# A change to a kernel

A Trainium2 kernel in raw Bass for eight cores. Each change is traced through the code before it is run; then its result is given, and at the end why.

## The inputs

The reference program's inputs, by name, type and shape, before any split over the cores:

~~~text
L0_attn_x: float32 [4, 2048, 256]
L0_attn_mask: bool [512, 512]
L0_attn_Wq: float32 [256, 256]
L0_attn_bq: float32 [256]
L0_attn_Wk: float32 [256, 256]
L0_attn_bk: float32 [256]
L0_attn_Wv: float32 [256, 256]
L0_attn_bv: float32 [256]
L0_attn_Wo: float32 [256, 256]
L0_attn_bo: float32 [256]
L0_ffn_w_gate: float32 [704, 256]
L0_ffn_w_up: float32 [704, 256]
L0_ffn_w_down: float32 [256, 704]
L0_c: float32 [4, 256]
L0_wmod: float32 [256, 1536]
~~~

## The kernel

This version passes the check below. Parts that the changes do not touch are left out, as marked.

~~~python
from contextlib import ExitStack
import concourse.bass as bass
from concourse import mybir
ALU = mybir.AluOpType
ACT = mybir.ActivationFunctionType
F32 = mybir.dt.float32
F32R = mybir.dt.float32r
AX_X = mybir.AxisListType.X
CORES = 8
P = 128
D = 256
COLUMNS = 17
DC = D // P
HEADS, DH = 16, 16
HPC = HEADS // DC
RG = 4
RW = P // RG
SETS = HEADS // RG
VE = DH + 1
FF = 704
FC = (FF + P - 1) // P
FL = FF - (FC - 1) * P
BLK = 16
SEQ = 2048
PAST = SEQ // 2 // P
OWN = SEQ // 2 // P
TILES = PAST + OWN
GT = 4
GW = GT * P
GROUPS = TILES // GT
LN_EPS = 1e-5
ATT_EPS = 1e-6
SIX = 1.0 / 6.0
TINY = 1e-12
ROUND_K = float(2 ** 22 - 4)
ROUND_C = float(2 ** 22 + 4)
TIE = 1.0 + 2.0 ** -22
HALF = FF // 2
UNITS = FC + 2 * DC
FFN_SLOT = TILES
FFN_LEAD = 4
GAIN_SLOT = 5
LAST_SLOT = FFN_SLOT + OWN + 3
SCALE_IN, DIVIDE_IN, ROUND_IN, FINISH_IN = ({k + lag: [k] for k in range(FC)} for lag in range(-1, 3))
# ... lines 45 to 47 left out
ABS_IN = dict(ROUND_IN)
WEIGHT_JOBS_IN = {4: [("gu", 0, 0, 0)], 5: [("gu", 0, 1, 0), ("gu", 0, 0, 1)], 6: [("gu", 0, 1, 1)], 7: [("gu", 1, 0, 0)],
                  8: [("gu", 1, 1, 0)], 9: [("gu", 1, 0, 1), ("gu", 1, 1, 1)], 11: [("wd", 0)], 13: [("wd", 1)], 14: [("wd", 2)]}
STATS_IN, NORM_IN = {0: 2, 1: 3}, {3: 2, 6: 3}
WARM_UP = 18
WEIGHT_JOBS = [job for s in sorted(WEIGHT_JOBS_IN) for job in WEIGHT_JOBS_IN[s]]
GU_JOBS = sum(job[0] == "gu" for job in WEIGHT_JOBS)
WD_JOBS = len(WEIGHT_JOBS) - GU_JOBS
def blocks(ap):
    return ap.rearrange("p (n b) -> p n b", b=BLK)
def per_block(ap, n):
    return ap.unsqueeze(2).broadcast_to([ap.shape[0], n, BLK])
def is_own(t):
    return PAST <= t < TILES
NO_JOBS = [[], [], [], []]
def front_jobs(s):
    g = s // GT + 1
    if g >= GROUPS:
        return None, NO_JOBS
    jobs = [[], [], ["xT0", "xT1"], []], [["q0"], [], ["q1", "k0"], ["k1"]], [["v0"], [], ["v1", "kt0"], ["kt1"]]
    return g, {1: jobs[0], 2: jobs[1] if g * GT >= PAST else NO_JOBS, 3: jobs[2] if g * GT >= PAST else NO_JOBS}.get(s % GT, NO_JOBS)
def work_banks():
    bank, turn = {}, 0
# ... lines 71 to 89 left out
def adaln_block(nc, x_first, x_own, columns, kv_bias, rows_in, wqkvT, woT_in, w_gate, w_up, w_down, wmod, out):
    x_tiles = (x_first.rearrange("(s p) d -> p s d", p=P), x_own.rearrange("(s p) d -> p s d", p=P))
    out_tiles = out.rearrange("(s p) d -> p s d", p=P)
    JOBS, BANK = work_banks()
    with ExitStack() as ctx:
        prep = ExitStack()
        def sb(name, shape, dtype=F32, stack=ctx):
            return stack.enter_context(nc.sbuf_tensor(name, shape, dtype))
        def sem(name):
            return ctx.enter_context(nc.semaphore(name))
        X = sb("X", [P, OWN, D])
# ... lines 101 to 104 left out
        ident = sb("ident", [P, P])
# ... lines 106 to 121 left out
        hqTH, hqTL = (sb(n, [P, 2, FC, P], F32R) for n in ("hqTH", "hqTL"))
# ... lines 123 to 150 left out
        qs = sb("qs", [P, 2 * D], stack=prep)
        gu_whole = sb("gu_whole", [P, FF], stack=prep)
        gsign, gabs = sb("gsign", [P, D], stack=prep), sb("gabs", [P, D], stack=prep)
        amax, sclr, rcp, nsc = (sb(n, [P, UNITS, 2 * D // BLK], stack=prep) for n in ("amax", "sclr", "rcp", "nsc"))
        prep.close()
        NX, NH = D // BLK, FF // BLK
        FA = FC // 2
        ha, h, hv = sb("f_ha", [P, 2, FC * P]), sb("f_h", [P, 2, FF]), sb("f_hv", [P, 2, FF])
        hs = sb("f_hs", [P, FF])
        f_xn, xc, h2 = sb("f_xn", [P, 2, D]), sb("f_xc", [P, 2, D]), sb("f_h2", [P, 4, D])
        xv, xa, xs, xq = sb("f_xv", [P, 2, D]), sb("f_xa", [P, 2, D]), sb("f_xs", [P, D]), sb("f_xq", [P, 2, D])
        xqTH, xqTL = (sb(n, [P, 2, DC, P], F32R) for n in ("f_xqTH", "f_xqTL"))
        xmax, xsc, xnsc, xr = (sb(n, [P, 4, NX]) for n in ("f_xmax", "f_xsc", "f_xnsc", "f_xr"))
        y_sb = sb("f_y_sb", [P, D])
        hmax, hsc, hnsc, hr = (sb(n, [P, 4, NH]) for n in ("f_hmax", "f_hsc", "f_hnsc", "f_hr"))
        banks = ctx.enter_context(nc.psum_tensor("banks", [P, 8, 512], F32))
        score = banks[:, 0:4].rearrange("p b (h n) -> p b h n", n=P)
        numT = banks[:, 4, :].rearrange("p (j n) -> p j n", j=SETS)
        numer = banks[:, 4, :].rearrange("p (h e) -> p h e", e=RW)
        state_sum = banks[:, 5, 0:HEADS * VE].rearrange("p (c h e) -> p c h e", c=DC, e=VE)
        gu_ps = [banks[:, 3 * p:3 * p + 3].rearrange("p b n -> p (b n)") for p in range(2)]
        xT_ps = [banks[:, 3 * p, 0:D].rearrange("p (c n) -> p c n", c=DC) for p in range(2)]
        hTb_ps = [banks[:, 3 * p + 1, 0:(FC - FA) * P] for p in range(2)]
        hTa_ps, y_ps = banks[:, 6, 0:FA * P], banks[:, 7, 0:D]
        in_x = [sem(f"in_x{g}") for g in range(GROUPS)]
        in_small, in_bias, in_rows, in_kv, in_q, in_wo, in_d = (
            sem(n) for n in ("in_small", "in_bias", "in_rows", "in_kv", "in_q", "in_wo", "in_d"))
        in_gu = [sem("in_gate"), sem("in_up")]
        in_mod = [sem(f"in_mod{j}") for j in range(2)]
        names = """consts zeroed silu_ready bqk_ready onecol_ready mod_full mod_ready kvb_ready
            kvbH_ready kvb_step kvb_parts_ready gain_full gain_step gain_ready rows_full rows_ready gabo_step gabo_ready
            wo_ready absmax_ready scale_ready nsc_ready rcp_ready v_ready a_ready s_ready q_ready wq_ready
            weights_full weightsH_ready guL_ready wdL_ready""".split()
        W = {n: sem("w_" + n) for n in names}
        names = """bn_ready stats_ready ve_ready rstd_ready nmr_ready xn_ready xT_ready hT_ready
            kvproj_ready vpast_ready kpast_ready qk_ready negative_ready exp_ready phi_ready q_one_ready
            v_full vext_ready kt_ready ktok_ready score_ready maskA_ready copyB_ready maskB_ready
            padded numT_ready numTsb_ready numer_ready den_ready rden_ready merged_ready kv_ready state_ready mT_ready mergedT_ready y_ready xg_ready
            x1_ready bn1_ready mv1_ready var1_ready rstd1_ready nmr1_ready""".split()
        S = {n: sem("att_" + n) for n in names}
        names = """xn xc h2 xmax xsc xnsc xr xv xa xs xqn xq xT xTH xTL gu sg h hmax hsc hnsc hr hv ha hs hqn hq hTa hTb
            hqTHa hqTHb hqTLa hqTLb y ysb out last_out pad""".split()
        F = {n: sem("f_" + n + "_ready") for n in names}
        stored = sem("stored")
        def after(engine, semaphore, count):
            if count > 0:
                engine.wait_ge(semaphore, count)
        units = [raw_gu[:, 2 * u:2 * u + 2, :].rearrange("p j d -> p (j d)") for u in range(FC)]
        units += [raw_d[:, r, HALF * n:HALF * n + HALF] for n in range(2) for r in range(DC)]
        width = [u.shape[1] for u in units]
        def weight_parts(job):
            if job[0] == "wd":
                k = 2 * job[1]
                if k + 2 < FC:
                    return "wd", [(P, 0, k), (P, D, k + 1)]
                return "wd", [(P, 0, k), (FL, D, k + 1)]
            _, m, kc, part = job
            w = 512 if part == 0 else FF - 512
            return "gu", (kc, m * FF + 512 * part, w)
        def last_of_part(n):
            return max([m + 1 for m in range(n) if WEIGHT_JOBS[m][3] == WEIGHT_JOBS[n][3]], default=0)
        def phi_of(t):
            return phiT[:, (t // GT) % 2, :, (t % GT) * P:(t % GT + 1) * P]
        def work(*job):
            return banks[:, BANK[job], :]
        def x_of(t):
            return X[:, t - PAST, :] if t >= PAST else x_past[:, t, :]
        QK = ("q0", "q1", "k0", "k1")
        def pieces(T):
            return ((0, FA * P), (FA * P, FF)) if T in (0, OWN - 1) else ((0, FF),)
        def made(T, piece=None):
            if T < 0:
                return 0
            return sum(len(pieces(t)) for t in range(T)) + (len(pieces(T)) if piece is None else piece + 1)
        block = ctx.enter_context(nc.Block())
        @block.sync
        def _(sp):
            def load_x(g):
                half, at = divmod(GT * g, PAST)
                target = (x_past, X)[half]
                sp.dma_start(target[:, at:at + GT, :], x_tiles[half][:, at:at + GT, :]).then_inc(in_x[g], 16)
            def load_gu(m, w):
                sp.dma_start(raw_gu[:, FC * m:FC * m + FC - 1, :],
                             w[0:(FC - 1) * P, :].rearrange("(j p) d -> p j d", p=P)).then_inc(in_gu[m], 16)
                sp.dma_start(raw_gu[0:FL, FC * m + FC - 1, :], w[(FC - 1) * P:FF, :]).then_inc(in_gu[m], 16)
            load_x(0)
            sp.dma_start(wmod_sb[:, :, 0:2 * D], wmod[:, 0:2 * D].rearrange("(j p) d -> p j d", p=P)).then_inc(in_mod[0], 16)
            sp.dma_start(wqkv[:, :, D:3 * D], wqkvT[:, D:3 * D].rearrange("(j p) d -> p j d", p=P)).then_inc(in_kv, 16)
            load_x(1)
            load_gu(0, w_gate)
            load_x(2)
            load_x(3)
            sp.dma_start(wmod_sb[:, :, 2 * D:6 * D], wmod[:, 2 * D:6 * D].rearrange("(j p) d -> p j d", p=P)).then_inc(in_mod[1], 16)
            load_gu(1, w_up)
            sp.dma_start(wqkv[:, :, 0:D], wqkvT[:, 0:D].rearrange("(j p) d -> p j d", p=P)).then_inc(in_q, 16)
            sp.dma_start(rows_sb[:].rearrange("p a d -> p (a d)"), rows_in).then_inc(in_rows, 16)
            sp.dma_start(wo_raw[:, :, :], woT_in.rearrange("(j p) d -> p j d", p=P)).then_inc(in_wo, 16)
            sp.dma_start(raw_d[:, :, :], w_down.rearrange("(j p) d -> p j d", p=P)).then_inc(in_d, 16)
            for T in range(OWN):
                if T < OWN - 1:
                    sp.wait_ge(F["out"], T + 1)
                else:
                    sp.wait_ge(F["last_out"], 1)
                sp.dma_start(out_tiles[:, T, :], X[:, T, :]).then_inc(stored, 16)
            sp.wait_ge(stored, 16 * OWN)
        @block.gpsimd
        def _(pool):
            def constants():
                for m in range(2):
                    nc.gpsimd.memset(raw_gu[FL:P, FC * m + FC - 1, :], 0.0).then_inc(W["zeroed"], 1)
                pool.wait_ge(W["zeroed"], 2)
                nc.gpsimd.memset(ident[:], 0.0).then_inc(W["consts"], 1)
                nc.gpsimd.memset(causal[:], 1.0).then_inc(W["consts"], 1)
                nc.gpsimd.memset(mhalf[:], -0.5).then_inc(W["consts"], 1)
# ... lines 265 to 272 left out
            def front_rstd(g):
                pool.wait_ge(S["ve_ready"], g + 1)
                nc.gpsimd.tensor_tensor(rstd[:, g], var_eps[:, g], mhalf[:], ALU.pow).then_inc(S["rstd_ready"], 1)
            def fp4_divide(k):
                n = width[k] // BLK
                pool.wait_ge(W["rcp_ready"], k + 1)
                after(pool, W["q_ready"], k - 1)
                nc.gpsimd.tensor_tensor(blocks(qv[:, k % 2, 0:width[k]]), blocks(units[k]),
                                        per_block(rcp[:, k, 0:n], n), ALU.mult).then_inc(W["v_ready"], 1)
# ... lines 282 to 295 left out
            def weights_low(job):
                n = WEIGHT_JOBS.index(job)
                kc, lo, w = weight_parts(job)[1]
                pool.wait_ge(W["weightsH_ready"], n + 1)
                nc.gpsimd.tensor_tensor(guL[:, kc, lo:lo + w], gu_whole[:, lo % FF:lo % FF + w], guH[:, kc, lo:lo + w],
                                        ALU.subtract).then_inc(W["guL_ready"], 1)
            def output_weights():
                pool.wait_ge(in_wo, 16)
                pool.wait_ge(in_rows, 16)
                pool.wait_ge(W["gabo_step"], 3)
                nc.gpsimd.tensor_tensor(woT[:], wo_raw[:], ga_row[:].unsqueeze(1).broadcast_to([P, DC, D]),
                                        ALU.mult).then_inc(W["wo_ready"], 1)
                nc.gpsimd.tensor_tensor(gabo[:], bo_row, ga_row[:], ALU.mult).then_inc(W["gabo_ready"], 1)
            def attention(s):
                if is_own(s):
                    u = s - PAST
                    b = sT[:, u % 2, HPC:HEADS]
                    pool.wait_ge(S["copyB_ready"], u + 1)
                    nc.gpsimd.affine_select(out=b, in_=b, compare_op=ALU.is_ge, fill=0.0, base=0,
                                            pattern=[[0, HPC], [1, P]], channel_multiplier=-1).then_inc(S["maskB_ready"], 1)
                if is_own(s - 3) and (s - 3) % 2:
                    n, two = (s - 3 - PAST) // 2 + 1, slice(s - 4 - PAST, s - 2 - PAST)
                    pool.wait_ge(S["var1_ready"], n)
                    nc.gpsimd.tensor_tensor(rstd1[:, two], var_eps1[:], mhalf[:, 0:2], ALU.pow).then_inc(S["rstd1_ready"], 1)
            def feed_forward(T):
                def there(ahead):
                    return 0 <= T + ahead < OWN
                if there(-3) and T - 3 < OWN - 1:
                    pool.wait_ge(F["ysb"], T - 2)
                    nc.gpsimd.tensor_tensor(X[:, T - 3, :], y_sb[:], X[:, T - 3, :], ALU.add).then_inc(F["out"], 1)
                if there(2):
                    x, t = T % 2, (T + 2) % 4
                    nc.gpsimd.tensor_scalar(xnsc[:, t, :], xmax[:, t, :], -SIX, -TINY, ALU.mult, ALU.min).then_inc(F["xnsc"], 1)
                    pool.wait_ge(F["xqn"], T + 3)
                    after(pool, F["xT"], T + 1)
                    pool.wait_ge(F["xnsc"], T + 3)
                    nc.gpsimd.tensor_tensor(blocks(xq[:, x, :]), blocks(xa[:, x, :]), per_block(xnsc[:, t, :], NX),
                                            ALU.mult).then_inc(F["xq"], 1)
                if there(3):
                    u, w = (T + 3) % 4, (T + 3) % 2
                    pool.wait_ge(F["xr"], T + 4)
                    after(pool, F["xs"], T + 2)
                    nc.gpsimd.tensor_tensor(blocks(xv[:, w, :]), blocks(h2[:, u, :]), per_block(xr[:, u, :], NX),
                                            ALU.mult).then_inc(F["xv"], 1)
                if there(-1):
                    p, t = (T - 1) % 2, (T - 1) % 4
                    if T == 1:
                        nc.gpsimd.memset(ha[:, :, FF:FC * P], 0.0).then_inc(F["pad"], 1)
                    nc.gpsimd.tensor_scalar(hnsc[:, t, :], hmax[:, t, :], -SIX, -TINY, ALU.mult, ALU.min).then_inc(F["hnsc"], 1)
                    pool.wait_ge(F["hnsc"], T)
                    for n, (lo, hi) in enumerate(pieces(T - 1)):
                        pool.wait_ge(F["hqn"], made(T - 1, n))
                        nc.gpsimd.tensor_tensor(blocks(ha[:, p, lo:hi]), blocks(ha[:, p, lo:hi]),
                                                per_block(hnsc[:, t, lo // BLK:hi // BLK], (hi - lo) // BLK),
                                                ALU.mult).then_inc(F["hq"], 1)
                if there(4):
                    x = T % 2
                    pool.wait_ge(F["xn"], T + 5)
                    nc.gpsimd.tensor_tensor(xc[:, x, :], f_xn[:, x, :], cb_row[:], ALU.mult).then_inc(F["xc"], 1)
                    pool.wait_ge(F["xc"], T + 5)
                    nc.gpsimd.tensor_tensor(h2[:, T % 4, :], xc[:, x, :], sb_row[:], ALU.add).then_inc(F["h2"], 1)
                if there(0):
                    for n, (lo, hi) in enumerate(pieces(T)):
                        pool.wait_ge(F["hr"], made(T, n))
                        after(pool, F["hs"], made(T - 2))
                        nc.gpsimd.tensor_tensor(blocks(hv[:, T % 2, lo:hi]), blocks(h[:, T % 2, lo:hi]),
                                                per_block(hr[:, T % 4, lo // BLK:hi // BLK], (hi - lo) // BLK),
                                                ALU.mult).then_inc(F["hv"], 1)
            constants()
            front_rstd(0)
            front_rstd(1)
            for s in range(-1, LAST_SLOT):
# ... lines 368 to 380 left out
                if is_own(s - 1):
                    pool.wait_ge(S["xn_ready"], (s - 1) // GT * GT + GT)
                    pool.wait_ge(W["gabo_ready"], 1)
                    nc.gpsimd.tensor_tensor(x_of(s - 1), x_of(s - 1), gabo[:], ALU.add).then_inc(S["xg_ready"], 1)
                if s >= FFN_SLOT - FFN_LEAD:
                    if s == FFN_SLOT - FFN_LEAD:
# ... lines 387 to 393 left out
        def _(act):
            def loads():
                act.dma_start(small[:], columns).then_inc(in_small, 16)
                act.dma_start(brow[:], kv_bias).then_inc(in_bias, 16)
            def condition():
                act.wait_ge(in_small, 16)
                nc.scalar.activation(siluT[:], cT, ACT.Silu).then_inc(W["silu_ready"], 1)
                nc.scalar.activation(silu_rep[:], cT.unsqueeze(2).broadcast_to([P, DC, P]), ACT.Silu).then_inc(W["silu_ready"], 1)
            def biases_high():
                act.wait_ge(W["kvb_ready"], 1)
                act.wait_ge(W["consts"], 5)
                nc.scalar.activation(kvbH[:], brow[:], ACT.Copy)
                nc.scalar.activation(onesR[:], ones[:], ACT.Copy).then_inc(W["kvbH_ready"], 1)
            def rows(n):
                act.wait_ge(W["rows_full"], n + 1)
                b = work("rows", n)
                if n == 0:
                    nc.scalar.activation(ga_row[:], b[:, 0:D], ACT.Copy)
                    nc.scalar.activation(sb_row[:], b[:, D:2 * D], ACT.Copy).then_inc(W["rows_ready"], 1)
                else:
                    nc.scalar.activation(cb_row[:], b[:, 0:D], ACT.Copy, bias=1.0).then_inc(W["rows_ready"], 1)
            def fp4_abs(k):
                act.wait_ge(W["v_ready"], k + 1)
                after(act, W["wq_ready"], k - 1)
                nc.scalar.activation(qa[:, k % 2, 0:width[k]], qv[:, k % 2, 0:width[k]], ACT.Abs,
                                     scale=ROUND_K).then_inc(W["a_ready"], 1)
# ... lines 420 to 433 left out
            def norm(g):
                act.wait_ge(S["nmr_ready"], g)
                act.wait_ge(in_x[g], 16)
                after(act, S["xT_ready"], 2 * g)
                for k in range(GT):
                    nc.scalar.activation(xn[:, k, :], x_of(GT * g + k), ACT.Identity, scale=rstd[:, g, k:k + 1],
                                         bias=nmr[:, g, k:k + 1]).then_inc(S["xn_ready"], 1)
            def modulate(g, ch):
                act.wait_ge(S["xT_ready"], 2 * g + ch + 1)
                if g == 0:
                    act.wait_ge(W["mod_ready"], 1)
                if g >= 2:
                    act.wait_ge(S["kvproj_ready"], GT * (g - 1))
                nc.scalar.activation(hT[:, g % 2, ch, :], work("front", g, f"xT{ch}"), ACT.Identity,
                                     scale=mod_f[:, 2 + ch:3 + ch], bias=mod_f[:, ch:ch + 1]).then_inc(S["hT_ready"], 1)
            def past_values(t):
                par, k = (t // GT) % 2, t % GT
                b = work("kv", t)
                act.wait_ge(S["kvproj_ready"], t + 1)
                after(act, S["kpast_ready"], t - 1)
                nc.scalar.activation(ek[:, t % 2, :], b[:, 0:D], ACT.Exp, bias=minus_one[:, 0:1])
                nc.scalar.activation(vext[:, par, k, :, 0:DH], b[:, D:2 * D].rearrange("p (h e) -> p h e", e=DH), ACT.Identity,
                                     scale=flag).then_inc(S["vpast_ready"], 1)
            def negative(g, j):
                n = 4 * (g - PAST // GT)
                act.wait_ge(S["qk_ready"], n + j + 1)
                if n + j == 0:
                    act.wait_ge(W["bqk_ready"], 1)
                after(act, S["phi_ready"], n - 1 + j)
                nc.scalar.activation(ex[:, j % 2, :], work("front", g, QK[j]), ACT.Relu,
                                     scale=-1.0, bias=bqkn[:, j:j + 1]).then_inc(S["negative_ready"], 1)
            def exponential(g, j):
                act.wait_ge(S["negative_ready"], 4 * (g - PAST // GT) + j + 1)
                nc.scalar.activation(ex[:, j % 2, :], ex[:, j % 2, :], ACT.Exp, scale=-1.0).then_inc(S["exp_ready"], 1)
            def queries_by_parity(t):
                u = t - PAST
                act.wait_ge(S["phi_ready"], 4 * (u // GT) + 4)
                after(act, S["score_ready"], u - 1)
                for e in range(2):
                    last = nc.scalar.activation(q_one[:, u % 2, :, e, :], phi_of(t)[:, 0:2, :], ACT.Identity, scale=parity[:, e:e + 1])
                last.then_inc(S["q_one_ready"], 1)
            def keys(g, j):
                act.wait_ge(S["kt_ready"], 2 * (g - PAST // GT) + j + 1)
                nc.scalar.activation(ktok[:, g % 2, 2 * j:2 * j + 2, :],
                                     work("front", g, f"kt{j}").rearrange("p (t d) -> p t d", t=2),
                                     ACT.Copy).then_inc(S["ktok_ready"], 1)
            def attention(s):
                g, jobs = front_jobs(s)
# ... lines 482 to 490 left out
                if is_own(s):
                    u = s - PAST
                    act.wait_ge(S["score_ready"], u + 1)
                    nc.scalar.activation(sT[:, u % 2, HPC:HEADS].rearrange("p h n -> p (h n)"),
                                         banks[:, 2:4].rearrange("p b n -> p (b n)"), ACT.Copy).then_inc(S["copyB_ready"], 1)
                if "q0" in jobs:
                    exponential(g, 0)
                if is_own(s - 2):
                    u = s - 2 - PAST
                    act.wait_ge(S["mT_ready"], u + 1)
                    nc.scalar.activation(mergedT[:, u % 2].rearrange("p c n -> p (c n)"), work("mT", s - 2)[:, 0:D],
                                         ACT.Copy).then_inc(S["mergedT_ready"], 1)
                if is_own(s - 1):
                    u = s - 1 - PAST
                    act.wait_ge(S["numT_ready"], u + 1)
                    after(act, S["numer_ready"], u)
                    nc.scalar.activation(numT_sb[:], numT, ACT.Copy).then_inc(S["numTsb_ready"], 1)
                if "xT0" in jobs:
                    modulate(g, 0)
# ... lines 510 to 514 left out
                if "kt0" in jobs:
                    keys(g, 0)
                    keys(g, 1)
            def feed_forward(T):
                def there(ahead):
                    return 0 <= T + ahead < OWN
                if there(-3) and T - 3 < OWN - 1:
                    act.wait_ge(F["y"], T - 2)
                    after(act, F["out"], T - 3)
                    nc.scalar.activation(y_sb[:], y_ps, ACT.Copy).then_inc(F["ysb"], 1)
                if there(-2):
                    p, b = T % 2, hTb_ps[T % 2]
                    act.wait_ge(F["hTa"], T - 1)
                    after(act, F["y"], T - 3)
                    nc.scalar.activation(hqTH[:, p, 0:FA, :].rearrange("p c n -> p (c n)"), hTa_ps, ACT.Copy).then_inc(F["hqTHa"], 1)
                    act.wait_ge(F["hTb"], T - 1)
                    nc.scalar.activation(hqTH[:, p, FA:FC, :].rearrange("p c n -> p (c n)"), b, ACT.Copy).then_inc(F["hqTHb"], 1)
                if there(2):
                    act.wait_ge(F["xv"], T + 3)
                    after(act, F["xq"], T + 1)
                    nc.scalar.activation(xa[:, T % 2, :], xv[:, T % 2, :], ACT.Abs, scale=ROUND_K).then_inc(F["xa"], 1)
                if there(-1):
                    after(act, F["hTb"], T - 2)
                    for n, (lo, hi) in enumerate(pieces(T - 1)):
                        act.wait_ge(F["hv"], made(T - 1, n))
                        nc.scalar.activation(ha[:, (T - 1) % 2, lo:hi], hv[:, (T - 1) % 2, lo:hi], ACT.Abs,
                                             scale=ROUND_K).then_inc(F["ha"], 1)
                if there(0):
                    act.wait_ge(F["gu"], T + 1)
                    after(act, F["hv"], made(T - 2))
                    nc.scalar.activation(h[:, T % 2, :], gu_ps[T % 2][:, 0:FF], ACT.Silu).then_inc(F["sg"], 1)
                if there(1):
                    act.wait_ge(F["xT"], T + 2)
                    after(act, F["gu"], T)
                    nc.scalar.activation(xqTH[:, (T + 1) % 2], xT_ps[(T + 1) % 2], ACT.Copy).then_inc(F["xTH"], 1)
                if there(4):
                    act.wait_ge(S["nmr1_ready"], (T + 4) // 2 + 1)
                    after(act, F["xc"], T + 3)
                    nc.scalar.activation(f_xn[:, T % 2, :], X[:, T + 4, :], ACT.Identity, scale=rstd1[:, T + 4:T + 5],
                                         bias=nmr1[:, T + 4:T + 5]).then_inc(F["xn"], 1)
# ... lines 555 to 578 left out
        def _(pe):
            emptied = [None] * 8
            def take(bank, until):
                if emptied[bank] is not None:
                    pe.wait_ge(*emptied[bank])
                emptied[bank] = until
                return banks[:, bank, :]
            def mod_columns(b, chunks):
                for n, j in enumerate(chunks):
                    for kc in range(DC):
                        last = nc.tensor.matmul(b[:, n:n + 1], wmod_sb[:, kc, j * P:(j + 1) * P], siluT[:, kc:kc + 1],
                                                start=(kc == 0), stop=(kc == DC - 1))
                return last
# ... lines 592 to 682 left out
            def scores(t):
                for ch in range(DC):
                    for r in range(RG):
                        rows = slice(32 * r, 32 * r + 32)
                        last = nc.tensor.matmul(score[:, r, 2 * ch:2 * ch + 2, :].rearrange("p h n -> p (h n)"),
                                                phi_of(t)[rows, 2 + ch, :], q_one[rows, (t - PAST) % 2, ch].rearrange("p e n -> p (e n)"))
                last.then_inc(S["score_ready"], 1)
# ... lines 690 to 708 left out
            def numerators_by_token(t):
                u = t - PAST
                b = banks[:, 4, :]
                pe.wait_ge(S["numTsb_ready"], u + 1)
                for j in range(SETS):
                    last = nc.tensor.transpose(b[:, j * P:(j + 1) * P], numT_sb[:, j, :], ident[:])
                last.then_inc(S["numer_ready"], 1)
# ... lines 716 to 770 left out
            def feed_forward(T):
                def there(ahead):
                    return 0 <= T + ahead < OWN
                if there(0):
                    p = T % 2
                    if T < 2:
                        for bank in range(3 * p, 3 * p + 3):
                            take(bank, None)
                    if T == 0:
                        pe.wait_ge(W["guL_ready"], GU_JOBS)
                        pe.wait_ge(W["wdL_ready"], WD_JOBS)
                    pe.wait_ge(F["xTL"], T + 1)
                    for piece in (0, 2, 1):
                        if piece == 1:
                            after(pe, F["hqTLb"], T - 1)
                        lo = 512 * piece
                        w = min(512, 2 * FF - lo)
                        products = [(x, g, kc) for kc in range(DC) for x, g in ((xqTH, guH), (xqTH, guL), (xqTL, guH))]
                        for n, (x, g, kc) in enumerate(products):
                            last = nc.tensor.matmul(banks[:, 3 * p + piece, 0:w], x[:, p, kc, :], g[:, kc, lo:lo + w],
                                                    start=(n == 0), stop=(n == len(products) - 1))
                    last.then_inc(F["gu"], 1)
                if there(1):
                    p = (T + 1) % 2
                    if T + 1 < 2:
                        take(3 * p, None)
                    pe.wait_ge(F["xq"], T + 2)
                    after(pe, F["h"], made(T - 1))
                    for ch in range(DC):
                        last = nc.tensor.transpose(xT_ps[p][:, ch, :], xq[:, p, ch * P:(ch + 1) * P], ident[:])
                    last.then_inc(F["xT"], 1)
                if there(-2):
                    p = T % 2
                    if T == 2:
                        take(7, None)
                    pe.wait_ge(F["hqTLa"], T - 1)
                    after(pe, F["ysb"], T - 2)
                    products = [(a, w, f) for f in range(FC) for a, w in ((hqTH, wdH), (hqTH, wdL), (hqTL, wdH))]
                    for n, (a, w, f) in enumerate(products):
                        rows = P if f < FC - 1 else FL
                        if f == FA and a is hqTH and w is wdH:
                            pe.wait_ge(F["hqTLb"], T - 1)
                        last = nc.tensor.matmul(y_ps, a[0:rows, p, f, :], w[0:rows, f, :],
                                                start=(n == 0), stop=(n == len(products) - 1))
                    last.then_inc(F["y"], 1)
                if there(-1):
                    p = (T - 1) % 2
                    if T == 1:
                        pe.wait_ge(F["pad"], 1)
                    pe.wait_ge(F["hq"], made(T - 1, 0))
                    after(pe, F["hqTLb"], T - 1)
                    if T == 1:
                        take(6, None)
                    for f in range(FA):
                        last = nc.tensor.transpose(hTa_ps[:, f * P:(f + 1) * P], ha[:, p, f * P:(f + 1) * P], ident[:])
                    last.then_inc(F["hTa"], 1)
                    pe.wait_ge(F["hq"], made(T - 1))
                    for f in range(FA, FC):
                        last = nc.tensor.transpose(hTb_ps[p][:, (f - FA) * P:(f - FA + 1) * P], ha[:, p, f * P:(f + 1) * P], ident[:])
                    last.then_inc(F["hTb"], 1)
            pe.wait_ge(W["consts"], 7)
            for _ in range(WARM_UP):
                nc.tensor.matmul(banks[:, 7, 0:P], ident[:], causal[:], start=True, stop=True)
            for job in JOBS[-1]:
                if job[0] == "front":
# ... lines 836 to 850 left out
        def _(dve):
            def modulation():
                b = work("mod")
                dve.wait_ge(W["mod_full"], 1)
                nc.vector.tensor_copy(mod_f[:, 0:2], b[:, 0:2])
                nc.vector.tensor_scalar(mod_f[:, 2:4], b[:, 2:4], 1.0, None, ALU.add).then_inc(W["mod_ready"], 1)
            def biases():
                dve.wait_ge(in_bias, 16)
                nc.vector.tensor_scalar(brow[:, 0:D], brow[:, 0:D], 1.0, None, ALU.add).then_inc(W["kvb_ready"], 1)
                dve.wait_ge(in_small, 16)
                nc.vector.tensor_scalar(bqk1[:], bqk, 1.0, None, ALU.add)
                nc.vector.tensor_scalar(bqkn[:], bqk, -1.0, None, ALU.mult).then_inc(W["bqk_ready"], 1)
                nc.vector.tensor_copy(vext[:, :, :, :, DH:VE].rearrange("p a t h e -> p (a t) (h e)"),
                                      flag.unsqueeze(1).broadcast_to([P, 2 * GT, HEADS])).then_inc(W["onecol_ready"], 1)
            def biases_low():
                dve.wait_ge(W["kvbH_ready"], 1)
                dve.wait_ge(W["consts"], 7)
                nc.vector.tensor_tensor(kvb_rest[:], brow[:], kvbH[:], ALU.subtract).then_inc(W["kvb_step"], 1)
                dve.wait_ge(W["kvb_step"], 1)
                nc.vector.tensor_scalar(brow[:], kvbH[:], ident[0:2, 0:1], None, ALU.mult).then_inc(W["kvb_step"], 1)
                dve.wait_ge(W["kvb_step"], 2)
                nc.vector.scalar_tensor_tensor(out=kvb_parts[:], in0=kvb_rest[:], scalar=ident[0:2, 1:2], in1=brow[:],
                                               op0=ALU.mult, op1=ALU.add).then_inc(W["kvb_parts_ready"], 1)
            def guarded(g, w, step, done, first):
                nc.vector.tensor_scalar(gsign[:, 0:w], g, 0.0, 2.0, ALU.is_ge, ALU.mult)
                nc.vector.tensor_scalar(gabs[:, 0:w], g, -1.0, 0.25, ALU.mult, ALU.max).then_inc(step, 1)
                dve.wait_ge(step, first + 1)
                nc.vector.tensor_tensor(gabs[:, 0:w], gabs[:, 0:w], g, ALU.max).then_inc(step, 1)
                dve.wait_ge(step, first + 2)
                nc.vector.scalar_tensor_tensor(out=g, in0=gsign[:, 0:w], scalar=-1.0, in1=gabs[:, 0:w],
                                               op0=ALU.add, op1=ALU.mult).then_inc(done, 1)
            def gain_columns():
                dve.wait_ge(W["gain_full"], 1)
                nc.vector.tensor_copy(gains[:], work("gain")[:, 0:DC]).then_inc(W["gain_step"], 1)
                dve.wait_ge(W["gain_step"], 1)
                guarded(gains[:], DC, W["gain_step"], W["gain_ready"], 1)
            def gain_row():
                dve.wait_ge(W["rows_ready"], 1)
                dve.wait_ge(W["gain_ready"], 1)
                guarded(ga_row[:], D, W["gabo_step"], W["gabo_step"], 0)
# ... lines 891 to 903 left out
            def fp4_round(k):
                w = width[k]
                dve.wait_ge(W["a_ready"], k + 1)
                after(dve, W["q_ready"], k)
                nc.vector.scalar_tensor_tensor(out=qs[:, 0:w], in0=qa[:, k % 2, 0:w], scalar=ROUND_C,
                                               in1=qv[:, k % 2, 0:w], op0=ALU.max, op1=ALU.add).then_inc(W["s_ready"], 1)
                dve.wait_ge(W["s_ready"], k + 1)
                nc.vector.scalar_tensor_tensor(out=qa[:, k % 2, 0:w], in0=qa[:, k % 2, 0:w], scalar=ROUND_C,
                                               in1=qs[:, 0:w], op0=ALU.max, op1=ALU.subtract).then_inc(W["q_ready"], 1)
            def weights_low(job):
                n = WEIGHT_JOBS.index(job)
                b = work("weights", *job)
                dve.wait_ge(W["weightsH_ready"], n + 1)
                for rows, col, k in weight_parts(job)[1]:
                    last = nc.vector.tensor_tensor(wdL[0:rows, k, :], b[0:rows, col:col + D], wdH[0:rows, k, :], ALU.subtract)
                last.then_inc(W["wdL_ready"], 1)
            def stats(g):
                dve.wait_ge(in_x[g], 16)
                after(dve, S["stats_ready"], g)
                for k in range(GT):
                    nc.vector.bn_stats(bnst[:, k, :], x_of(GT * g + k)).then_inc(S["bn_ready"], 1)
                dve.wait_ge(S["bn_ready"], 4 * g + 4)
                for k in range(GT):
                    last = nc.vector.bn_aggr(mv[:, g, k, :], bnst[:, k, :])
                last.then_inc(S["stats_ready"], 1)
                dve.wait_ge(S["stats_ready"], g + 1)
                nc.vector.tensor_scalar(var_eps[:, g], mv[:, g, :, 1], LN_EPS, None, ALU.add).then_inc(S["ve_ready"], 1)
            def norm_shift(g):
                dve.wait_ge(S["rstd_ready"], g + 1)
                nc.vector.scalar_tensor_tensor(out=nmr[:, g], in0=mv[:, g, :, 0], scalar=-1.0, in1=rstd[:, g],
                                               op0=ALU.mult, op1=ALU.mult).then_inc(S["nmr_ready"], 1)
            def first_norm():
                dve.wait_ge(S["rstd_ready"], 1)
                for k in range(GT):
                    nc.vector.tensor_scalar(xn[:, k, :], x_of(k), mv[:, 0, k, 0:1], rstd[:, 0, k:k + 1], ALU.subtract,
                                            ALU.mult).then_inc(S["xn_ready"], 1)
            def first_modulate():
                dve.wait_ge(S["xT_ready"], 2)
                dve.wait_ge(W["mod_ready"], 1)
                nc.vector.tensor_scalar(hT[:, 0, 1, :], work("front", 0, "xT1"), mod_f[:, 3:4], mod_f[:, 1:2], ALU.mult,
                                        ALU.add).then_inc(S["hT_ready"], 1)
            def past_keys(t):
                par, k = (t // GT) % 2, t % GT
                dve.wait_ge(S["vpast_ready"], t + 1)
                nc.vector.scalar_tensor_tensor(out=ktok[:, par, k, :], in0=work("kv", t)[:, 0:D], scalar=1.0,
                                               in1=ek[:, t % 2, :], op0=ALU.max, op1=ALU.min).then_inc(S["kpast_ready"], 1)
            def phi(g, j):
                n = 4 * (g - PAST // GT) + j + 1
                dve.wait_ge(S["exp_ready"], n)
                if n == 1:
                    dve.wait_ge(S["xn_ready"], PAST)
                nc.vector.scalar_tensor_tensor(out=phiT[:, g % 2, j, :], in0=work("front", g, QK[j]),
                                               scalar=bqk1[:, j:j + 1], in1=ex[:, j % 2, :],
                                               op0=ALU.add, op1=ALU.max).then_inc(S["phi_ready"], 1)
            def values(g, j):
                dve.wait_ge(S["v_full"], 2 * (g - PAST // GT) + j + 1)
                if j == 0:
                    dve.wait_ge(S["kv_ready"], GT * (g - 1))
                    dve.wait_ge(in_rows, 16)
                b = work("front", g, f"v{j}")
                two = vext[:, g % 2, 2 * j:2 * j + 2]
                nc.vector.memset(two[:, :, :, DH:VE], 1.0)
                for k in range(2):
                    last = nc.vector.tensor_tensor(two[:, k, :, 0:DH], b[:, k * D:(k + 1) * D].rearrange("p (h e) -> p h e", e=DH),
                                                   bv_row.rearrange("p (h e) -> p h e", e=DH), ALU.add)
                last.then_inc(S["vext_ready"], 1)
            def attention(s):
# ... lines 971 to 998 left out
                if is_own(s - 2):
                    u, t = s - 2 - PAST, s - 2
                    dve.wait_ge(S["y_ready"], u + 1)
                    dve.wait_ge(S["xg_ready"], u + 1)
                    nc.vector.tensor_tensor(x_of(t), work("y", t)[:, 0:D], x_of(t), ALU.add).then_inc(S["x1_ready"], 1)
                if is_own(s - 1):
                    o = s - 1 - PAST
                    dve.wait_ge(S["numer_ready"], o + 1)
                    nc.vector.tensor_scalar(den[:], numer[:, :, DH], ATT_EPS, None, ALU.add).then_inc(S["den_ready"], 1)
                    dve.wait_ge(S["den_ready"], o + 1)
                    nc.vector.reciprocal(rden[:], den[:]).then_inc(S["rden_ready"], 1)
# ... lines 1010 to 1014 left out
                if is_own(s - 2):
                    dve.wait_ge(S["x1_ready"], u + 1)
                    nc.vector.bn_stats(bnst1[:, u % 2, :], x_of(t)).then_inc(S["bn1_ready"], 1)
                    if u % 2:
# ... lines 1019 to 1023 left out
                        dve.wait_ge(S["mv1_ready"], u // 2 + 1)
                        nc.vector.tensor_scalar(var_eps1[:], mv1[:, :, 1], LN_EPS, None, ALU.add).then_inc(S["var1_ready"], 1)
                if is_own(s - 3) and (s - 3) % 2:
                    n, two = (s - 3 - PAST) // 2 + 1, slice(s - 4 - PAST, s - 2 - PAST)
                    dve.wait_ge(S["rstd1_ready"], n)
                    nc.vector.scalar_tensor_tensor(out=nmr1[:, two], in0=mv1[:, :, 0], scalar=-1.0, in1=rstd1[:, two],
                                                   op0=ALU.mult, op1=ALU.mult).then_inc(S["nmr1_ready"], 1)
            def feed_forward(T):
                def there(ahead):
                    return 0 <= T + ahead < OWN
                if T - 3 == OWN - 1:
                    dve.wait_ge(F["y"], T - 2)
                    nc.vector.tensor_tensor(X[:, T - 3, :], y_ps, X[:, T - 3, :], ALU.add).then_inc(F["last_out"], 1)
                if there(-2):
                    p, b = T % 2, hTb_ps[T % 2]
                    dve.wait_ge(F["hqTHa"], T - 1)
                    nc.vector.tensor_tensor(hqTL[:, p, 0:FA, :].rearrange("p c n -> p (c n)"), hTa_ps,
                                            hqTH[:, p, 0:FA, :].rearrange("p c n -> p (c n)"), ALU.subtract).then_inc(F["hqTLa"], 1)
                    dve.wait_ge(F["hqTHb"], T - 1)
                    nc.vector.tensor_tensor(hqTL[:, p, FA:FC, :].rearrange("p c n -> p (c n)"), b,
                                            hqTH[:, p, FA:FC, :].rearrange("p c n -> p (c n)"), ALU.subtract).then_inc(F["hqTLb"], 1)
                x, u = T % 2, (T + 3) % 4
                if there(2):
                    dve.wait_ge(F["xa"], T + 3)
                    after(dve, F["xqn"], T + 2)
                    nc.vector.scalar_tensor_tensor(out=xs[:], in0=xa[:, x, :], scalar=ROUND_C, in1=xv[:, x, :],
                                                   op0=ALU.max, op1=ALU.add).then_inc(F["xs"], 1)
                if there(3):
                    dve.wait_ge(F["h2"], T + 4)
# ... lines 1053 to 1061 left out
                parts = list(enumerate(pieces(T - 1))) if there(-1) else [(0, None)]
                for n, columns_ in parts:
                    if there(-1):
                        p, (lo, hi) = (T - 1) % 2, columns_
                        dve.wait_ge(F["ha"], made(T - 1, n))
                        after(dve, F["hqn"], made(T - 1, n) - 1)
                        nc.vector.scalar_tensor_tensor(out=hs[:, lo:hi], in0=ha[:, p, lo:hi], scalar=ROUND_C, in1=hv[:, p, lo:hi],
                                                       op0=ALU.max, op1=ALU.add).then_inc(F["hs"], 1)
                    if there(3) and n == 0:
                        dve.wait_ge(F["xsc"], T + 4)
                        nc.vector.reciprocal(xr[:, u, :], xsc[:, u, :]).then_inc(F["xr"], 1)
                    if there(-1):
                        dve.wait_ge(F["hs"], made(T - 1, n))
                        nc.vector.scalar_tensor_tensor(out=ha[:, p, lo:hi], in0=ha[:, p, lo:hi], scalar=ROUND_C, in1=hs[:, lo:hi],
                                                       op0=ALU.max, op1=ALU.subtract).then_inc(F["hqn"], 1)
                if there(0):
                    t = T % 4
                    for n, (lo, hi) in enumerate(pieces(T)):
                        m, of_blocks = made(T, n), slice(lo // BLK, hi // BLK)
                        dve.wait_ge(F["sg"], T + 1)
# ... lines 1082 to 1099 left out
            def fp4_steps(s):
                for k in ROUND_IN.get(s, []):
                    fp4_round(k)
                for k in SCALE_IN.get(s, []):
                    fp4_scales(k)
# ... lines 1105 to 1135 left out
def kernel(**inputs):
# ... lines 1137 to 1153 left out
    for core in range(CORES):
# ... lines 1155 to 1159 left out
    arg = {n: nc.dram_tensor(n, a.shape, mybir.dt.from_np(a.dtype), kind="ExternalInput").ap() for n, a in maps[0].items()}
    out = nc.dram_tensor("out", (half, x.shape[2]), F32, kind="ExternalOutput").ap()
# ... lines 1162 to 1166 left out
~~~

## The check

Each version is built for the chip and then run in the instruction-level simulator with its race detector on. The run must end, and the outputs must be finite and agree with the reference within bounds. A version can fail by a data race, a semaphore race, a deadlock, NaN or inf, wrong values, a read of memory that it has not written, or a refusal by the build. The simulator fills memory that was never written with NaN and refuses most reads of bytes that still belong to an earlier tile. The race detector takes semaphore waits and drains, with what follows from them, as order. Queue order serves between TensorE's matmuls and transposes, except in the row-tile case below; on another engine it does not order a compute instruction's write after an earlier compute instruction's read, whatever the distance. It also counts as data races, when nothing orders them, two engines on one PSUM bank and 32-partition quadrant, reads included; two matmuls from different row tiles of one tiling mode into one bank and quadrant; and two Pool instructions in which different Q7 cores both read or both write the same 16 partitions, the cores being counted from each operand's start partition. A wait on an engine's compute instruction covers its earlier compute instructions. Most reads of SBUF or PSUM bytes last written under another tensor's name are refused, padding included.

## Change 1, to the kernel above

~~~diff
--- before.py
+++ after.py
@@ -154,14 +154,13 @@
         amax, sclr, rcp, nsc = (sb(n, [P, UNITS, 2 * D // BLK], stack=prep) for n in ("amax", "sclr", "rcp", "nsc"))
         prep.close()
         NX, NH = D // BLK, FF // BLK
-        FA = FC // 2
+        FA = 4
         ha, h, hv = sb("f_ha", [P, 2, FC * P]), sb("f_h", [P, 2, FF]), sb("f_hv", [P, 2, FF])
         hs = sb("f_hs", [P, FF])
         f_xn, xc, h2 = sb("f_xn", [P, 2, D]), sb("f_xc", [P, 2, D]), sb("f_h2", [P, 4, D])
         xv, xa, xs, xq = sb("f_xv", [P, 2, D]), sb("f_xa", [P, 2, D]), sb("f_xs", [P, D]), sb("f_xq", [P, 2, D])
         xqTH, xqTL = (sb(n, [P, 2, DC, P], F32R) for n in ("f_xqTH", "f_xqTL"))
         xmax, xsc, xnsc, xr = (sb(n, [P, 4, NX]) for n in ("f_xmax", "f_xsc", "f_xnsc", "f_xr"))
-        y_sb = sb("f_y_sb", [P, D])
         hmax, hsc, hnsc, hr = (sb(n, [P, 4, NH]) for n in ("f_hmax", "f_hsc", "f_hnsc", "f_hr"))
         banks = ctx.enter_context(nc.psum_tensor("banks", [P, 8, 512], F32))
         score = banks[:, 0:4].rearrange("p b (h n) -> p b h n", n=P)
@@ -170,8 +169,8 @@
         state_sum = banks[:, 5, 0:HEADS * VE].rearrange("p (c h e) -> p c h e", c=DC, e=VE)
         gu_ps = [banks[:, 3 * p:3 * p + 3].rearrange("p b n -> p (b n)") for p in range(2)]
         xT_ps = [banks[:, 3 * p, 0:D].rearrange("p (c n) -> p c n", c=DC) for p in range(2)]
-        hTb_ps = [banks[:, 3 * p + 1, 0:(FC - FA) * P] for p in range(2)]
-        hTa_ps, y_ps = banks[:, 6, 0:FA * P], banks[:, 7, 0:D]
+        ha_ps = [gu_ps[p][:, FF:2 * FF] for p in range(2)]
+        hTa_ps, hTb_ps, y_ps = banks[:, 6, :], banks[:, 7, D:2 * D], banks[:, 7, 0:D]
         in_x = [sem(f"in_x{g}") for g in range(GROUPS)]
         in_small, in_bias, in_rows, in_kv, in_q, in_wo, in_d = (
             sem(n) for n in ("in_small", "in_bias", "in_rows", "in_kv", "in_q", "in_wo", "in_d"))
@@ -189,7 +188,7 @@
             x1_ready bn1_ready mv1_ready var1_ready rstd1_ready nmr1_ready""".split()
         S = {n: sem("att_" + n) for n in names}
         names = """xn xc h2 xmax xsc xnsc xr xv xa xs xqn xq xT xTH xTL gu sg h hmax hsc hnsc hr hv ha hs hqn hq hTa hTb
-            hqTHa hqTHb hqTLa hqTLb y ysb out last_out pad""".split()
+            hqTHa hqTHb hqTLa hqTLb y out pad""".split()
         F = {n: sem("f_" + n + "_ready") for n in names}
         stored = sem("stored")
         def after(engine, semaphore, count):
@@ -247,10 +246,7 @@
             sp.dma_start(wo_raw[:, :, :], woT_in.rearrange("(j p) d -> p j d", p=P)).then_inc(in_wo, 16)
             sp.dma_start(raw_d[:, :, :], w_down.rearrange("(j p) d -> p j d", p=P)).then_inc(in_d, 16)
             for T in range(OWN):
-                if T < OWN - 1:
-                    sp.wait_ge(F["out"], T + 1)
-                else:
-                    sp.wait_ge(F["last_out"], 1)
+                sp.wait_ge(F["out"], T + 1)
                 sp.dma_start(out_tiles[:, T, :], X[:, T, :]).then_inc(stored, 16)
             sp.wait_ge(stored, 16 * OWN)
         @block.gpsimd
@@ -320,9 +316,6 @@
             def feed_forward(T):
                 def there(ahead):
                     return 0 <= T + ahead < OWN
-                if there(-3) and T - 3 < OWN - 1:
-                    pool.wait_ge(F["ysb"], T - 2)
-                    nc.gpsimd.tensor_tensor(X[:, T - 3, :], y_sb[:], X[:, T - 3, :], ALU.add).then_inc(F["out"], 1)
                 if there(2):
                     x, t = T % 2, (T + 2) % 4
                     nc.gpsimd.tensor_scalar(xnsc[:, t, :], xmax[:, t, :], -SIX, -TINY, ALU.mult, ALU.min).then_inc(F["xnsc"], 1)
@@ -518,26 +511,21 @@
             def feed_forward(T):
                 def there(ahead):
                     return 0 <= T + ahead < OWN
-                if there(-3) and T - 3 < OWN - 1:
-                    act.wait_ge(F["y"], T - 2)
-                    after(act, F["out"], T - 3)
-                    nc.scalar.activation(y_sb[:], y_ps, ACT.Copy).then_inc(F["ysb"], 1)
                 if there(-2):
-                    p, b = T % 2, hTb_ps[T % 2]
+                    p = T % 2
                     act.wait_ge(F["hTa"], T - 1)
                     after(act, F["y"], T - 3)
                     nc.scalar.activation(hqTH[:, p, 0:FA, :].rearrange("p c n -> p (c n)"), hTa_ps, ACT.Copy).then_inc(F["hqTHa"], 1)
                     act.wait_ge(F["hTb"], T - 1)
-                    nc.scalar.activation(hqTH[:, p, FA:FC, :].rearrange("p c n -> p (c n)"), b, ACT.Copy).then_inc(F["hqTHb"], 1)
+                    nc.scalar.activation(hqTH[:, p, FA:FC, :].rearrange("p c n -> p (c n)"), hTb_ps, ACT.Copy).then_inc(F["hqTHb"], 1)
                 if there(2):
                     act.wait_ge(F["xv"], T + 3)
                     after(act, F["xq"], T + 1)
                     nc.scalar.activation(xa[:, T % 2, :], xv[:, T % 2, :], ACT.Abs, scale=ROUND_K).then_inc(F["xa"], 1)
                 if there(-1):
-                    after(act, F["hTb"], T - 2)
                     for n, (lo, hi) in enumerate(pieces(T - 1)):
                         act.wait_ge(F["hv"], made(T - 1, n))
-                        nc.scalar.activation(ha[:, (T - 1) % 2, lo:hi], hv[:, (T - 1) % 2, lo:hi], ACT.Abs,
+                        nc.scalar.activation(ha_ps[(T - 1) % 2][:, lo:hi], hv[:, (T - 1) % 2, lo:hi], ACT.Abs,
                                              scale=ROUND_K).then_inc(F["ha"], 1)
                 if there(0):
                     act.wait_ge(F["gu"], T + 1)
@@ -781,8 +769,8 @@
                         pe.wait_ge(W["wdL_ready"], WD_JOBS)
                     pe.wait_ge(F["xTL"], T + 1)
                     for piece in (0, 2, 1):
-                        if piece == 1:
-                            after(pe, F["hqTLb"], T - 1)
+                        if piece == 2:
+                            after(pe, F["hqn"], made(T - 2))
                         lo = 512 * piece
                         w = min(512, 2 * FF - lo)
                         products = [(x, g, kc) for kc in range(DC) for x, g in ((xqTH, guH), (xqTH, guL), (xqTL, guH))]
@@ -801,10 +789,8 @@
                     last.then_inc(F["xT"], 1)
                 if there(-2):
                     p = T % 2
-                    if T == 2:
-                        take(7, None)
                     pe.wait_ge(F["hqTLa"], T - 1)
-                    after(pe, F["ysb"], T - 2)
+                    after(pe, F["out"], T - 2)
                     products = [(a, w, f) for f in range(FC) for a, w in ((hqTH, wdH), (hqTH, wdL), (hqTL, wdH))]
                     for n, (a, w, f) in enumerate(products):
                         rows = P if f < FC - 1 else FL
@@ -818,15 +804,17 @@
                     if T == 1:
                         pe.wait_ge(F["pad"], 1)
                     pe.wait_ge(F["hq"], made(T - 1, 0))
-                    after(pe, F["hqTLb"], T - 1)
+                    after(pe, F["hqTLa"], T - 1)
                     if T == 1:
                         take(6, None)
+                        take(7, None)
                     for f in range(FA):
                         last = nc.tensor.transpose(hTa_ps[:, f * P:(f + 1) * P], ha[:, p, f * P:(f + 1) * P], ident[:])
                     last.then_inc(F["hTa"], 1)
                     pe.wait_ge(F["hq"], made(T - 1))
+                    after(pe, F["hqTLb"], T - 1)
                     for f in range(FA, FC):
-                        last = nc.tensor.transpose(hTb_ps[p][:, (f - FA) * P:(f - FA + 1) * P], ha[:, p, f * P:(f + 1) * P], ident[:])
+                        last = nc.tensor.transpose(hTb_ps[:, (f - FA) * P:(f - FA + 1) * P], ha[:, p, f * P:(f + 1) * P], ident[:])
                     last.then_inc(F["hTb"], 1)
             pe.wait_ge(W["consts"], 7)
             for _ in range(WARM_UP):
@@ -1031,16 +1019,16 @@
             def feed_forward(T):
                 def there(ahead):
                     return 0 <= T + ahead < OWN
-                if T - 3 == OWN - 1:
+                if there(-3):
                     dve.wait_ge(F["y"], T - 2)
-                    nc.vector.tensor_tensor(X[:, T - 3, :], y_ps, X[:, T - 3, :], ALU.add).then_inc(F["last_out"], 1)
+                    nc.vector.tensor_tensor(X[:, T - 3, :], y_ps, X[:, T - 3, :], ALU.add).then_inc(F["out"], 1)
                 if there(-2):
-                    p, b = T % 2, hTb_ps[T % 2]
+                    p = T % 2
                     dve.wait_ge(F["hqTHa"], T - 1)
                     nc.vector.tensor_tensor(hqTL[:, p, 0:FA, :].rearrange("p c n -> p (c n)"), hTa_ps,
                                             hqTH[:, p, 0:FA, :].rearrange("p c n -> p (c n)"), ALU.subtract).then_inc(F["hqTLa"], 1)
                     dve.wait_ge(F["hqTHb"], T - 1)
-                    nc.vector.tensor_tensor(hqTL[:, p, FA:FC, :].rearrange("p c n -> p (c n)"), b,
+                    nc.vector.tensor_tensor(hqTL[:, p, FA:FC, :].rearrange("p c n -> p (c n)"), hTb_ps,
                                             hqTH[:, p, FA:FC, :].rearrange("p c n -> p (c n)"), ALU.subtract).then_inc(F["hqTLb"], 1)
                 x, u = T % 2, (T + 3) % 4
                 if there(2):
@@ -1065,14 +1053,15 @@
                         p, (lo, hi) = (T - 1) % 2, columns_
                         dve.wait_ge(F["ha"], made(T - 1, n))
                         after(dve, F["hqn"], made(T - 1, n) - 1)
-                        nc.vector.scalar_tensor_tensor(out=hs[:, lo:hi], in0=ha[:, p, lo:hi], scalar=ROUND_C, in1=hv[:, p, lo:hi],
+                        after(dve, F["hTb"], T - 2)
+                        nc.vector.scalar_tensor_tensor(out=hs[:, lo:hi], in0=ha_ps[p][:, lo:hi], scalar=ROUND_C, in1=hv[:, p, lo:hi],
                                                        op0=ALU.max, op1=ALU.add).then_inc(F["hs"], 1)
                     if there(3) and n == 0:
                         dve.wait_ge(F["xsc"], T + 4)
                         nc.vector.reciprocal(xr[:, u, :], xsc[:, u, :]).then_inc(F["xr"], 1)
                     if there(-1):
                         dve.wait_ge(F["hs"], made(T - 1, n))
-                        nc.vector.scalar_tensor_tensor(out=ha[:, p, lo:hi], in0=ha[:, p, lo:hi], scalar=ROUND_C, in1=hs[:, lo:hi],
+                        nc.vector.scalar_tensor_tensor(out=ha[:, p, lo:hi], in0=ha_ps[p][:, lo:hi], scalar=ROUND_C, in1=hs[:, lo:hi],
                                                        op0=ALU.max, op1=ALU.subtract).then_inc(F["hqn"], 1)
                 if there(0):
                     t = T % 4
~~~

### Trace

1. Hunks in order.
 - `FA` goes 3 to 4; it feeds `pieces`, `hTa`, `hTb` and the `hqTH`/`hqTL` slices. `y_sb` goes.
 - `ha_ps[p]` is new, at `gu_ps[p][:, 704:1408]`. `hTb_ps` moves from bank 3p+1 to bank 7 columns 256:512, one buffer for both parities. `hTa_ps` is all of bank 6, and `y_ps` stays at bank 7 columns 0:256.
 - Semaphores `ysb` and `last_out` go.
 - SP waits on `out` for all tiles.
 - Pool loses the residual add.
 - ACT loses the `y_sb` copy and the wait `after(act, F["hTb"], T - 2)`, and now writes |hv| to `ha_ps`.
 - PE gu: the `hqTLb` wait before piece 1 becomes an `hqn` wait before piece 2.
 - PE y: `take(7)` moves out, and the `ysb` wait becomes an `out` wait.
 - PE hT: waits `hqTLa`, then `hqTLb` before the b part; it takes banks 6 and 7 at T=1.
 - DVE: adds `y_ps` to X for every tile, reads `hTb_ps` in bank 7, waits on `hTb`, and takes `in0` from `ha_ps` in both rounding ops.

2. Shapes. `FC` is 6, so `hTa` is 4*128 = 512 fp32, one whole bank. `hTb` is 2*128 = 256 columns, 256:512 of bank 7. The a slices are 512 wide and the b slices 256, matching `hqTH[:, p, FA:FC]`. `pieces(0)` is (0,512),(512,704); both are multiples of 16. All shapes agree.

3. Operand legality. ACT writes fp32 to PSUM. The two DVE rounding ops take one PSUM tensor (`ha_ps`) and one SBUF tensor (`hv` or `hs`). The residual add takes `y_ps` and X. Per the Trainium skill's PSUM page, a VectorE instruction may have one tensor input in PSUM, so each is legal. Pool still touches only SBUF `ha`, which DVE writes under that name first. The pad columns 704:768 of `ha` are still set by Pool and waited for through `pad`.

4. Are the bytes under `ha_ps` free when written? `ha_ps[0]` covers bank 1 columns 192:512 and bank 2 columns 0:384, the up half. ACT writes piece n after `hv >= made(T-1, n)`, and `hv` follows `hr`, after the product with the up half for that piece. The product's lines are left out, but `h` is counted per piece by `made`. The bytes are free by that chain; the banks need their own step.

5. PE rewriting gu banks. At T=2 piece 0 goes to bank 0, which `ha_ps` does not use. Before piece 2, `hqn >= made(0)` = 2, both pieces of tile 0. Piece 1 (bank 1) comes after that wait. At T=5 (middle) the wait is `made(3)` = 5, counting 2+1+1+1, which is every piece through tile 3. At T=7 it is `made(5)` = 7. DVE's last reads of `ha_ps` for the same parity are covered.

6. `ha` as written by DVE: the old ACT guard on `hTb` is replaced by `after(dve, F["hTb"], T - 2)`, ahead of `hs` and hence of the `hqn` write. At T=3 it asks 1, so tile 0's transposes are done. This closes the overwrite of `ha[:, 0]` by tile 2.

7. Do ACT and DVE meet in a bank on the split tiles? At slot 1, ACT writes piece 0 of `ha_ps[0]` (bank 1 from 192, bank 2 columns 0:192) and raises `ha` to 1. It then waits `hv >= 2` and writes piece 1, bank 2 columns 192:384. DVE waits `ha >= 1` and reads piece 0, bank 2 included, for `hs`, then again for `hqn`. Piece 1 of `hv` comes from Pool in slot 0, gated by `hr >= 2` and `after(pool, F["hs"], made(-2))`, which is 0. Neither depends on DVE's slot 1 reads. DVE's reads need only `ha >= 1`. Nothing printed orders ACT's write of piece 1 in bank 2 against those reads, in all quadrants. The Trainium skill's PSUM page says that a different address in the same bank and quadrant still collides. This is a conflict.

8. Bank 7 now has two uses; y of tile T-2 first. PE in slot 2 waits `hqTLa >= 1`, `out` has no count yet, and it starts the y products for f=0..3 into bank 7. Its wait on `hqTLb` comes only at `f == FA`, after twelve matmuls. Meanwhile ACT reads `hTb_ps` (bank 7) for `hqTHb`, and DVE reads it for `hqTLb` after `hqTLa`.
 Does an earlier PE wait cover it? The old `after(pe, F["hqTLb"], T - 1)` ahead of gu piece 1 is gone; `hqn >= 2` comes from DVE slot 1. `xTL`, `xq >= 4` and `h >= made(1)` ask for counts that belong to the preparation of tiles 2 and 3 and to tile 1; the producer of `xTL` is left out, but `hqTLb` of tile 0 is DVE slot 2 work and no printed wait reaches it. DVE issues `hqTLb` after `hqTLa` plus a wait on ACT, exactly while PE has been released. The same occurs in slots 3 to 9.

9. Bank 7 after y. In slot 2 PE ends y(0), then waits `hq` and `hqTLb >= 1`, and transposes tile 1 into `hTb_ps`. DVE's add of y(0) in slot 3 waits only `y >= 1` and reads bank 7. PE's transposes need no `out`; `out >= 1` is asked only before y(1). This is another unordered pair in the same bank.

10. Accumulation bits: the y group is opened and closed before the following transposes in PE order, so no partial sum is cleared. Values are not harmed by `start`.

11. Deadlock? DVE in slot 3 waits `y >= 1`, from PE slot 2, which needs `hqTLb >= 1` from DVE slot 2. PE in slot 3 waits `out >= 1`, from the head of DVE slot 3. No cycle appears. SP's `out` reaches 8 at T=10, within LAST_SLOT, whose last slot gives T=10. `take(7)` at T=1 precedes the first use at the hT stage.

12. Weighing: the byte-level dependencies are carefully covered, but the bank-level ones are not. Steps 7, 8 and 9 give three independent pairs of engines on one bank and quadrant with no order; step 7 is met first, in slot 1, and step 8 recurs on every tile. The check counts these as data races. Wrong values or a hang would not come sooner. The forecast is a data race.

Verdict before the run: it fails with a data race (chance of passing: 3 in 100).

### Result

The version failed with a data race.

~~~text
PsumBankConflict: PSUM bank conflict (core 0): Activation WRITE(banks) and the earlier DVE READ(banks) both use PSUM bank 2, partitions 0-31, and nothing orders them: the earlier instruction is DVE instruction #244 and engine Activation is only synchronized with DVE instructions through #243.
Prior Instruction I-2512 : DVE TensorTensor wait:S[f_sg_ready]>=1 out=[dt.float32@f_h_set+512:[[1408, 128], [1, 192]]] in=[dt.float32@f_h_set+512:[[1408, 128], [1, 192]], dt.float32@banks_set+1216:[[4096, 128], [1, 192]]] op=AluOpType.mult  update:S[f_h_ready]++1
Current Instruction I-747 : ACT Activation wait:S[f_hv_ready]>=1 out=[dt.float32@banks_set+704:[[4096, 128], [1, 512]]] in=[dt.float32@f_hv_set:[[1408, 128], [1, 512]], 0, 4194300, 0] func=ActivationFunctionType.Abs  update:S[f_ha_ready]++1
~~~

## Trying a fix

The message sets ACT's first `Abs` (offset 704, 512 wide, `f_hv_ready` >= 1) against DVE #244, the `f_h_ready` product at 1216 = 704 + 512, 192 wide. They are pieces 0 and 1 of tile 0. Piece 0 spans banks 1 and 2, and piece 1 lies in bank 2. The first `hv` count follows only piece 0's product, so the new `ha_ps` destination races the second. ACT has to wait for all `h` counts.

Step 7's pair, ACT's second write against DVE's reads, needs DVE to wait for all `ha` counts. Steps 8 and 9 are the same slip in bank 7, set off by moving `hTb_ps` beside `y_ps`. Returning it to bank 3p+1, dead once `hqn` is complete, separates them and avoids holding PE for the residual add.

~~~diff
--- before.py
+++ after.py
@@ -171,5 +171,6 @@
         xT_ps = [banks[:, 3 * p, 0:D].rearrange("p (c n) -> p c n", c=DC) for p in range(2)]
         ha_ps = [gu_ps[p][:, FF:2 * FF] for p in range(2)]
-        hTa_ps, hTb_ps, y_ps = banks[:, 6, :], banks[:, 7, D:2 * D], banks[:, 7, 0:D]
+        hTb_ps = [banks[:, 3 * p + 1, 0:(FC - FA) * P] for p in range(2)]
+        hTa_ps, y_ps = banks[:, 6, :], banks[:, 7, 0:D]
         in_x = [sem(f"in_x{g}") for g in range(GROUPS)]
         in_small, in_bias, in_rows, in_kv, in_q, in_wo, in_d = (
@@ -518,5 +519,5 @@
                     nc.scalar.activation(hqTH[:, p, 0:FA, :].rearrange("p c n -> p (c n)"), hTa_ps, ACT.Copy).then_inc(F["hqTHa"], 1)
                     act.wait_ge(F["hTb"], T - 1)
-                    nc.scalar.activation(hqTH[:, p, FA:FC, :].rearrange("p c n -> p (c n)"), hTb_ps, ACT.Copy).then_inc(F["hqTHb"], 1)
+                    nc.scalar.activation(hqTH[:, p, FA:FC, :].rearrange("p c n -> p (c n)"), hTb_ps[p], ACT.Copy).then_inc(F["hqTHb"], 1)
                 if there(2):
                     act.wait_ge(F["xv"], T + 3)
@@ -524,4 +525,5 @@
                     nc.scalar.activation(xa[:, T % 2, :], xv[:, T % 2, :], ACT.Abs, scale=ROUND_K).then_inc(F["xa"], 1)
                 if there(-1):
+                    act.wait_ge(F["h"], made(T - 1))
                     for n, (lo, hi) in enumerate(pieces(T - 1)):
                         act.wait_ge(F["hv"], made(T - 1, n))
@@ -772,4 +774,6 @@
                         if piece == 2:
                             after(pe, F["hqn"], made(T - 2))
+                        if piece == 1:
+                            after(pe, F["hqTLb"], T - 1)
                         lo = 512 * piece
                         w = min(512, 2 * FF - lo)
@@ -790,4 +794,6 @@
                 if there(-2):
                     p = T % 2
+                    if T == 2:
+                        take(7, None)
                     pe.wait_ge(F["hqTLa"], T - 1)
                     after(pe, F["out"], T - 2)
@@ -808,12 +814,10 @@
                     if T == 1:
                         take(6, None)
-                        take(7, None)
                     for f in range(FA):
                         last = nc.tensor.transpose(hTa_ps[:, f * P:(f + 1) * P], ha[:, p, f * P:(f + 1) * P], ident[:])
                     last.then_inc(F["hTa"], 1)
                     pe.wait_ge(F["hq"], made(T - 1))
-                    after(pe, F["hqTLb"], T - 1)
                     for f in range(FA, FC):
-                        last = nc.tensor.transpose(hTb_ps[:, (f - FA) * P:(f - FA + 1) * P], ha[:, p, f * P:(f + 1) * P], ident[:])
+                        last = nc.tensor.transpose(hTb_ps[p][:, (f - FA) * P:(f - FA + 1) * P], ha[:, p, f * P:(f + 1) * P], ident[:])
                     last.then_inc(F["hTb"], 1)
             pe.wait_ge(W["consts"], 7)
@@ -1029,5 +1033,5 @@
                                             hqTH[:, p, 0:FA, :].rearrange("p c n -> p (c n)"), ALU.subtract).then_inc(F["hqTLa"], 1)
                     dve.wait_ge(F["hqTHb"], T - 1)
-                    nc.vector.tensor_tensor(hqTL[:, p, FA:FC, :].rearrange("p c n -> p (c n)"), hTb_ps,
+                    nc.vector.tensor_tensor(hqTL[:, p, FA:FC, :].rearrange("p c n -> p (c n)"), hTb_ps[p],
                                             hqTH[:, p, FA:FC, :].rearrange("p c n -> p (c n)"), ALU.subtract).then_inc(F["hqTLb"], 1)
                 x, u = T % 2, (T + 3) % 4
@@ -1052,5 +1056,5 @@
                     if there(-1):
                         p, (lo, hi) = (T - 1) % 2, columns_
-                        dve.wait_ge(F["ha"], made(T - 1, n))
+                        dve.wait_ge(F["ha"], made(T - 1))
                         after(dve, F["hqn"], made(T - 1, n) - 1)
                         after(dve, F["hTb"], T - 2)
~~~

All products of a tile now precede ACT's writes of `ha_ps`, and both writes precede DVE's reads. The b transposes follow complete `hqn` through `hq`; `gu` waits for `hqTLb` before rewriting their bank. Bank 7 serves only y, whose reuse waits for `out`. The added counts come from earlier slots or from work that does not need the waiting instruction, so no cycle appears. What remains is a reader of these banks in the left-out lines. Chance of passing: 88 in 100.

The patched version passed the check.

The run confirms that the patched waits and bank layout satisfy the check, though not that each hunk is needed; it was not run on a chip. The patch cures the fault. It gives up two overlaps on split tiles, that of ACT's first write with DVE's product for piece 1 and that of ACT's second write with DVE's first rounding, and it gives up the b part's move to bank 7. PE is still held for the residual add before the next y, by `after(pe, F["out"], T - 2)`; only the b transposes are spared such a wait. "Bank 7 serves only y" holds only within `feed_forward`: the warm-up matmuls also write `banks[:, 7, 0:P]`. That the first `hv` count follows only piece 0's product rests partly on left-out lines.

## Why change 1 failed

The deciding rule is that two engines on one bank and quadrant must be ordered, whatever the addresses; the check states it, and so does the Trainium skill's PSUM page. Before the change, ACT wrote |hv| to `ha` in SBUF, where a wait per piece was enough because no bank was shared.

By that page an actual overlap on a chip raises `PSUM_COLLISION`, and the colliding reader, here DVE's product, mostly gets wrong data, while a write that collides only with a read landed intact. Whether these two instructions would overlap in time on a chip was not tested.

The trace in hindsight. Step 7 came closest: it saw that piece 0 spills into bank 2 and that no wait covers the bank. The pair it named is a neighbour of the reported one.

Step 12 is false in "step 7 is met first, in slot 1": the run stopped at ACT's piece 0 write against slot 0's product for piece 1, an access step 7 never tested. Step 4 deferred the banks to a later step, and that product was then left out.

Steps 8 and 9 name further pairs that the printed waits leave open, though no run reached them; step 8 rested partly on the unseen producer of `xTL`. In the patched version ACT and DVE each wait for the tile's whole count before they touch `ha_ps`, and `hTb_ps` is back in bank 3p+1, away from `y_ps`.

To carry over. When a split tile is written back into PSUM with one wait per piece, work out which banks each piece spans and check its wait against every other engine's outstanding access to those banks in the same quadrants, including reads that belong to the other piece.
